# A change to a kernel

A Trainium2 kernel in raw Bass. Each change is traced through the code before it is run; then its result is given, and at the end why.

## The inputs

The reference program's inputs, by name, type and shape:

~~~text
x: float32 [3125, 128]
src: int32 [50000]
dst: int32 [50000]
edge_attr_128: float32 [50000, 128]
edge_type_6: int32 [50000]
node_type_3: int32 [3125]
L0_gnn_Wk: float32 [2, 3, 128, 128]
L0_gnn_Wq: float32 [2, 3, 128, 128]
L0_gnn_Wv: float32 [2, 3, 128, 128]
L0_gnn_Wa: float32 [2, 3, 128, 128]
L0_gnn_W_att: float32 [2, 4, 6, 32, 32]
L0_gnn_W_msg: float32 [2, 4, 6, 32, 32]
L0_gnn_pri: float32 [2, 4, 6]
L0_gnn_skip: float32 [2, 3]
L0_gnn_ln_g: float32 [2, 128]
L0_gnn_ln_b: float32 [2, 128]
L0_gnn_agg_w: float32 [2]
L0_gnn_agg_g: float32 [128]
L0_gnn_agg_b: float32 [128]
L1_gnn_Wq: float32 [128, 128]
L1_gnn_bq: float32 [128]
L1_gnn_Wk: float32 [128, 128]
L1_gnn_bk: float32 [128]
L1_gnn_Wv: float32 [128, 128]
L1_gnn_bv: float32 [128]
L1_gnn_Wo: float32 [128, 128]
L1_gnn_bo: float32 [128]
L1_gnn_Wc: float32 [128, 8]
L1_gnn_bc: float32 [8]
L1_gnn_W1: float32 [128, 512]
L1_gnn_b1: float32 [512]
L1_gnn_W2: float32 [512, 128]
L1_gnn_b2: float32 [128]
L1_gnn_g1: float32 [128]
L1_gnn_be1: float32 [128]
L1_gnn_g2: float32 [128]
L1_gnn_be2: float32 [128]
~~~

## The kernel

This version passes the check below. Parts that the changes do not touch are left out, as marked.

~~~python
import math
from contextlib import ExitStack
import numpy as np
import concourse.bass as bass
from concourse import mybir
from concourse.alu_op_type import AluOpType as ALU
F32 = mybir.dt.float32
BF16 = mybir.dt.bfloat16
I32 = mybir.dt.int32
ACT = mybir.ActivationFunctionType
X = mybir.AxisListType.X
P = 128
# ... lines 13 to 29 left out
QUADS = TILES // QUAD
# ... lines 31 to 49 left out
REAL = -(-EDGES // P)
# ... lines 51 to 57 left out
def edges_below(n, side):
    f = math.sqrt(min(n, NODES) / NODES)
    return EDGES * f + side * SIGMAS * math.sqrt(EDGES * f * (1.0 - f))
# ... lines 61 to 106 left out
STEP_LIST, QUAD_STEPS = make_steps()
# ... lines 108 to 265 left out
def count_inversions(nc, g):
    with Phase(nc, "order") as p:
        made, summed = p.sem("made"), p.sem("summed")
# ... lines 269 to 273 left out
        with p.block() as block:
            @block.vector
            def _(dve):
# ... lines 277 to 283 left out
                dve.wait_ge(summed, 1)
                ch(v.tensor_copy(g.unordered[:], total[0:1, 0:1]))
            @block.tensor
            def _(pe):
# ... lines 288 to 290 left out
                mm.then_inc(summed, 1)
# ... lines 292 to 326 left out
def count_keys(nc, g, groups, before, name):
# ... lines 328 to 330 left out
    with Phase(nc, name) as p:
# ... lines 332 to 334 left out
        summed = [p.sem(f"summed{h}") for h in range(2)]
# ... lines 336 to 338 left out
        with p.block() as block:
            @block.vector
            def _(dve):
                nc.vector.memset(before[:, 0:1], 0.0).then_inc(zeroed, 1)
                with dve.Fori(0, pairs) as i:
                    for h in range(2):
                        dve.wait_ge(summed[h], i)
# ... lines 346 to 355 left out
            def _(pe):
                with pe.Fori(0, pairs) as i:
                    for h in range(2):
                        pe.wait_ge(kept[h], i)
                        pe.wait_ge(marked[h], i + 1)
                        nc.tensor.matmul(tot[h][:, 0:CT * G], g.ones_bf[:], oh[:, h].rearrange("p t g -> p (t g)"),
                                         start=True, stop=True).then_inc(summed[h], 1)
            @block.scalar
            def _(act):
                with act.Fori(0, pairs) as i:
                    for h in range(2):
                        act.wait_ge(summed[h], i + 1)
# ... lines 368 to 370 left out
def count_blocks(nc, g, starts, name):
    G, CT = BLOCKS, 2 * CH
    pairs = TILES // (2 * CT)
    with Phase(nc, name) as p:
# ... lines 375 to 379 left out
        summed = [p.sem(f"summed{h}") for h in range(2)]
        made, cleared = p.sem("made"), p.sem("cleared")
        with p.block() as block:
            @block.vector
            def _(dve):
                v, ch = nc.vector, Chain(dve, made)
                v.memset(zeros[:], 0.0).then_inc(cleared, 1)
                with dve.Fori(0, pairs) as i:
                    for h in range(2):
                        dve.wait_ge(summed[h], i)
                        v.tensor_tensor(oh[:, h], spread(g.keys[:, bass.ds((i * 2 + h) * CT, CT)], 2, G),
                                        spread(g.iota[:, 0:G], 1, CT), ALU.is_equal).then_inc(marked[h], 1)
                for h in range(2):
                    dve.wait_ge(summed[h], pairs)
# ... lines 394 to 398 left out
            def _(pe):
                pe.wait_ge(cleared, 1)
                nc.tensor.matmul(sums[:, 0:CT * G], zeros[:, 0:P], zeros[:], start=True, stop=True)
                with pe.Fori(0, pairs) as i:
                    for h in range(2):
                        pe.wait_ge(marked[h], i + 1)
                        nc.tensor.matmul(sums[:, 0:CT * G], g.ones_bf[:], oh[:, h].rearrange("p t g -> p (t g)"),
                                         start=False, stop=True, skip_group_check=True).then_inc(summed[h], 1)
def place_keys(nc, g, groups, before, name, records_to=None, positions=None, edge_attributes=False):
# ... lines 408 to 918 left out
class OneHots:
# ... lines 920 to 938 left out
    def expand(self, pe, n, h, banks, parts):
        words = path_words(self.nc, pe, self.g.tab_dst, n, QUAD, QUAD)
        for k, (_, _, node, slot) in enumerate(words):
            for a in range(3):
                mm = self.nc.tensor.matmul(flat(banks[:, bass.ds(slot, 1), :]), self.oht[:, h, k * P:(k + 1) * P],
                                           flat(parts[:, bass.ds(node, 1), a, :]), start=False, stop=True, skip_group_check=True)
        return mm
# ... lines 946 to 948 left out
def gather_scores(nc, g, heads, with_values, tab, idx, near, name):
    H = heads
    W = 2 * D if with_values else D
    with Phase(nc, name) as p:
# ... lines 953 to 960 left out
        indexed, multiplied, scored, summed, cleared, turn = (
            p.sem(n) for n in ("indexed", "multiplied", "scored", "summed", "cleared", "turn"))
# ... lines 963 to 966 left out
        with p.block() as block:
# ... lines 968 to 1005 left out
            def _(pe):
                pe.wait_ge(cleared, 1)
                ones.turn(pe, 0, 0).then_inc(ones.flipped, 1)
                def quad(i, j, parity):
# ... lines 1010 to 1017 left out
                    ones.expand(pe, n, parity, near_rows, near).then_inc(multiplied, 1)
# ... lines 1019 to 1022 left out
            def _(dve):
# ... lines 1024 to 1027 left out
                def quad(i, j, parity):
# ... lines 1029 to 1035 left out
                    wait(dve, summed, m - 1)
# ... lines 1037 to 1043 left out
                    v.tensor_reduce(g.score[:, bass.ds(m * QUAD, QUAD), 0:H],
                                    prod[:, half].rearrange("p t (h d) -> p t h d", h=H), X, ALU.add).then_inc(summed, 1)
                quad_laps(dve, quad)
                dve.wait_ge(summed, QUADS)
# ... lines 1048 to 1213 left out
def aggregate(nc, g, table, name, weighted):
    width = D if weighted else MSG
    with Phase(nc, name) as p:
# ... lines 1217 to 1232 left out
        with p.block() as block:
# ... lines 1234 to 1265 left out
            else:
                @block.gpsimd
                def _(pool):
                    def weigh(i, j, steps):
                        pool.wait_ge(landed[j], i * 16 + 16)
                        rows = ring[:, j].rearrange("p t (h d) -> p t h d", h=HEADS0)
                        w = g.score[:, bass.ds((i * RING + j) * CH, CH), 0:HEADS0]
                        nc.gpsimd.tensor_tensor(rows, rows, spread(w, 3, D // HEADS0), ALU.mult)\
                            .then_inc(ready, 1)
                    laps(pool, weigh, tail=False, peel=False)
# ... lines 1276 to 1323 left out
def make_plan(tables):
# ... lines 1325 to 1327 left out
    soften = weigh = adding = half0 = half1 = 0
    for k, grp in enumerate(GROUPS_OF):
# ... lines 1330 to 1333 left out
        weigh = max(u + 5, weigh)
        weighed = {}
        for i, (q, _, _) in enumerate(grp.parts()):
            put(weigh + i, "weigh", k, i)
            weighed[q] = weigh + i
        weigh += len(grp.parts())
# ... lines 1340 to 1354 left out
    return {u: sorted(stages, key=lambda stage: stage[0] not in ("heat", "sum", "weigh")) for u, stages in at.items()}
# ... lines 1356 to 1388 left out
def edge_chunks(half, before=0):
# ... lines 1390 to 1419 left out
        before, after = p.sb("before", [P, TILES], I32), p.sb("after", [P, TILES], I32)
# ... lines 1421 to 1505 left out
def stream_layer(nc, g, w, layer, x, y, tab_in, tab_out):
# ... lines 1507 to 1511 left out
    with Phase(nc, f"stream{layer}") as p:
# ... lines 1513 to 1549 left out
        marked, flipped, copied, expanded, scored, summed = (
            p.sem(n) for n in ("marked", "flipped", "copied", "expanded", "scored", "summed"))
# ... lines 1552 to 1561 left out
        tiles_of = lambda q: range(q * QUAD, min(q * QUAD + QUAD, REAL))
        filled = lambda q: 16 * sum(len(tiles_of(c)) for c in range(q, QUADS, SLOTS))
# ... lines 1564 to 1567 left out
        with p.block() as block:
            @block.gpsimd
            def _(pool):
                for q in reversed(range(QUADS)):
                    if q + SLOTS < QUADS:
                        pool.wait_ge(added, QUAD_ITEMS[q + SLOTS])
                    for t in tiles_of(q):
# ... lines 1575 to 1578 left out
            def _(pe):
# ... lines 1580 to 1587 left out
                def expand(q, t):
                    at, blocks = t % QUAD, range(FIRST[t], LAST[t] + 1)
                    for b in blocks:
                        k = STEP_AT[t, b] - QUAD_STEPS[q][0]
                        for a in range(3):
                            mm = t_.matmul(near_rows[place(q) % 2][:, at, :], oht[:, place(q) % sheets, k * P:(k + 1) * P], g.q_parts[:, b, a, :],
                                           start=(b == blocks[0] and a == 0), stop=(b == blocks[-1] and a == 2))
                    if t == tiles_of(q)[-1]:
                        mm.then_inc(expanded, 1)
                def stage(name, k, i=0):
# ... lines 1598 to 1600 left out
                    if name == "scores":
                        pe.wait_ge(summed, place(grp.lo // QUAD) + 1)
# ... lines 1603 to 1668 left out
                def side(u):
                    for s in plan.get(u, ()):
                        stage(*s)
# ... lines 1672 to 1678 left out
                for n in range(QUADS + 1):
                    q = QUADS - 1 - n
                    for j in range(4):
                        if n < QUADS and j < len(tiles_of(q)):
# ... lines 1683 to 1688 left out
                            expand(q, tiles_of(q)[j])
                        side(4 * n + j)
# ... lines 1691 to 1695 left out
                for u in range(4 * (QUADS + 1), last_slot + 1):
                    side(u)
            @block.vector
            def _(dve):
# ... lines 1700 to 1709 left out
                def multiply(q):
                    n = len(tiles_of(q))
                    at = at_ring(q * QUAD)
                    half = place(q) % 2
                    dve.wait_ge(expanded, place(q) + 1)
                    dve.wait_ge(gathered[q % SLOTS], filled(q))
                    wait(dve, summed, place(q) - 1)
                    v.tensor_tensor(prod[:, half, 0:n], ring[:, at:at + n, D:2 * D], near_rows[half][:, 0:n, :], ALU.mult)\
                        .then_inc(scored, 1)
                def reduce(q):
                    n = len(tiles_of(q))
                    dve.wait_ge(scored, place(q) + 1)
                    v.tensor_reduce(score[:, q * QUAD:q * QUAD + n, :],
                                    prod[:, place(q) % 2, 0:n].rearrange("p t (h d) -> p t h d", h=HEADS0), X, ALU.add).then_inc(summed, 1)
# ... lines 1724 to 1729 left out
                def stage(name, k, i=0):
# ... lines 1731 to 1759 left out
                    elif name == "weigh":
# ... lines 1761 to 1801 left out
                def side(u):
                    for s in plan.get(u, ()):
                        stage(*s)
# ... lines 1805 to 1813 left out
                for n in range(QUADS + 1):
                    q = QUADS - 1 - n
                    side(4 * n)
                    if n:
                        multiply(q + 1)
                    side(4 * n + 1)
                    if n:
                        reduce(q + 1)
                    side(4 * n + 2)
                    if tables and q >= 2:
                        mark(q - 2)
                    side(4 * n + 3)
                for u in range(4 * (QUADS + 1), last_slot + 1):
                    side(u)
# ... lines 1828 to 1831 left out
            def _(act):
# ... lines 1833 to 1904 left out
                def side(u):
                    for a in plan.get(u, ()):
                        stage(*a)
# ... lines 1908 to 1916 left out
                act.wait_ge(ready, 3)
                act.wait_ge(chain, 2)
                if tables:
                    keep_turned(QUADS - 1)
                for n in range(QUADS + 1):
                    side(4 * n)
                    if tables and n + 1 < QUADS:
                        keep_turned(QUADS - 2 - n)
                    for j in range(1, 4):
                        side(4 * n + j)
                        if not tables and j % 2:
                            for c in edge_chunks(2 * n + j // 2):
                                keep_edges(c)
                for u in range(4 * (QUADS + 1), last_slot + 1):
                    side(u)
                if tables:
                    act.wait_ge(tab_sent, BLOCKS * 16)
                else:
                    for j in range(2):
                        act.wait_ge(rows_out[j], 32 * (QUADS // 2))
            @block.sync
            def _(sp):
                for q in reversed(range(QUADS)):
                    n, seq = QUAD_STEPS[q][1], place(q)
                    marks = oh[:, OH_AT[q]:OH_AT[q] + n, :].rearrange("p k e -> p (k e)")
                    sheet = oht[:, seq % sheets, 0:n * P]
                    if tables:
                        sp.wait_ge(marked, seq + 1)
                        wait(sp, oh_sent[seq % 4], 16 * (seq // 4))
                        sp.dma_start(g.by_edge_marks[q, :, 0:n * P], marks).then_inc(oh_sent[seq % 4], 16)
                        sp.wait_ge(copied, seq + 1)
                        sp.dma_start(g.by_node_marks[q, :, 0:n * P], sheet).then_inc(oht_sent[seq % 2], 16)
                    else:
                        for half in range(2):
                            for c in edge_chunks(2 * (seq + EDGES_AHEAD) + half, 2 * EDGES_AHEAD if seq == 0 and half == 0 else 0):
                                wait(sp, edge_summed, c - EDGE_SLOTS + 1)
                                sp.dma_start(edges[:, c % EDGE_SLOTS], g.ins["edge_attr"][:, c * QUAD * P:(c + 1) * QUAD * P])\
                                    .then_inc(edges_in[c % EDGE_SLOTS], 16)
                        wait(sp, expanded, seq - 2)
                        sp.dma_start(sheet, g.by_node_marks[q, :, 0:n * P]).then_inc(oht_in[seq % 3], 16)
                        if OH_OLD[q] is not None:
                            sp.wait_ge(heated, QUAD_ITEMS[OH_OLD[q]])
                        wait(sp, oh_in[seq % 4], 16 * (seq // 4))
                        sp.dma_start(marks, g.by_edge_marks[q, :, 0:n * P]).then_inc(oh_in[seq % 4], 16)
                if tables:
                    for j in range(4):
                        sp.wait_ge(oh_sent[j], 16 * len(range(j, QUADS, 4)))
                    for j in range(2):
                        sp.wait_ge(oht_sent[j], 16 * len(range(j, QUADS, 2)))
HALVES = 2
SOFTEN1 = (("scores", 0), ("ends", 1), ("back", 2), ("raise", 3), ("probs", 4))
SHEETS = 3
BIASES = 4
OH_LATE = 2
MSG_SLOTS = 6
KEY_TILES = 16
# ... lines 1973 to 1979 stand in the diff
def chunk_of(q):
    return KEY_CHUNKS - 1 - q * QUAD // KEY_TILES
def key_stages():
    at = {}
    for c in range(KEYS_FIRST, KEY_CHUNKS):
        first, n = key_chunk(c)
        m = place((first + n - 1) // QUAD)
        at.setdefault(m - KEYS_AHEAD, []).append(("mark_keys", c))
        at.setdefault(m - KEYS_AHEAD + 1, []).append(("place_keys", c))
    return at
def make_attention_plan():
    at = {}
    def put(u, *stage):
        at.setdefault(u, []).append(stage)
    soften = adding = 0
    divided_at = {}
    for k, grp in enumerate(GROUPS_OF):
        u = max(4 * (place(grp.lo // QUAD) + 1) + 2, soften)
        for name, d in SOFTEN1:
            for h in range(HALVES):
                put(u + d + h, name, k, h)
        put(u + 6, "part", k, 0)
        soften = u + 6
        for i, (b, q, _, _) in enumerate(grp.items()):
            adding = max(adding, u + 7)
            put(adding, "sum", k, i)
            adding += 1
            if ITEM_AT[k, i] + 1 == BLOCK_ITEMS[b]:
                put(adding, "divide", BLOCKS - 1 - b, 0)
                divided_at[b] = adding
    for k, i, _, q, _, _ in ITEM_LIST:
        for later in range(QUADS):
            if OH_OLD[later] is not None and q >= OH_OLD[later]:
                assert place(GROUPS_OF[k].lo // QUAD) <= place(later) + OH_LATE
    for q in range(QUADS):
        assert divided_at[FIRST[q * QUAD]] < SEND_FROM + 4 * place(q)
    return {u: sorted(stages, key=lambda stage: stage[0] != "sum") for u, stages in at.items()}
def attention(nc, g, w):
    plan = make_attention_plan()
    last_slot = max(max(plan), SEND_FROM + 4 * QUADS + 7)
    keys_at = key_stages()
    with Phase(nc, "attend") as p:
        space = p.sb("ring", [P, ASK_SLOTS * QUAD * D])
        ring = space[:].rearrange("p (t d) -> p t d", d=D)
        sent = space[:, 0:MSG_SLOTS * QUAD * MSG].rearrange("p (s t d) -> p s t d", s=MSG_SLOTS, t=QUAD)
        oh = p.sb("oh", [P, OH_RING, P], BF16)
        oht = p.sb("oht", [P, SHEETS, WIDEST * P], BF16)
        score = p.sb("score", [P, HALVES, TILES, HEADS0])
        spare, used = g.layer_weights[:, BLOCKS * D:], [0]
        def room(space, n):
            used[0] += n
            return space[:, used[0] - n:used[0]]
        prod = room(spare, 2 * QUAD * D).rearrange("p (a t d) -> p a t d", a=2, t=QUAD)
        fw, bw, expo = (room(spare, HALVES * P).rearrange("p (h e) -> p h e", h=HALVES) for _ in range(3))
        left = room(spare, MOST * HEADS1).rearrange("p (t h) -> p t h", h=HEADS1)
        key_pos = room(spare, KEY_TILES * BLOCKS)
# ... lines 2036 to 2055 left out
        vals = [p.ps(f"vals{h}", [P, QUAD, P]) for h in range(2)]
# ... lines 2057 to 2060 left out
        scattered = [p.sem(f"scattered{s}") for s in range(MSG_SLOTS)]
        bias_in = [p.sem(f"bias_in{j}") for j in range(BIASES)]
        expanded, scored, summed, ready, chain, begun, cleared = (
            p.sem(n) for n in ("expanded", "scored", "summed", "ready", "chain", "begun", "cleared"))
# ... lines 2065 to 2069 left out
        tiles_of = lambda q: range(q * QUAD, min(q * QUAD + QUAD, REAL))
        filled = lambda q: 16 * sum(len(tiles_of(c)) for c in range(q, QUADS, ASK_SLOTS))
        left_from = lambda m: 16 * sum(len(tiles_of(QUADS - 1 - n)) for n in range(m % MSG_SLOTS, m, MSG_SLOTS))
        at_ring = lambda t: t % (ASK_SLOTS * QUAD)
        with p.block() as block:
            @block.gpsimd
            def _(pool):
                for q in reversed(range(QUADS)):
                    if q + ASK_SLOTS < QUADS:
                        pool.wait_ge(scored, place(q + ASK_SLOTS) + 1)
                    for t in tiles_of(q):
# ... lines 2081 to 2084 left out
                for m in range(QUADS):
                    q = QUADS - 1 - m
                    slot = m % MSG_SLOTS
# ... lines 2088 to 2090 left out
                    for t in tiles_of(q):
# ... lines 2092 to 2094 left out
                for slot in range(MSG_SLOTS):
                    pool.wait_ge(scattered[slot], left_from(slot + -(-(QUADS - slot) // MSG_SLOTS) * MSG_SLOTS))
            @block.sync
            def _(sp):
# ... lines 2099 to 2105 left out
                for seq in range(2 * QUADS):
                    q = QUADS - 1 - seq % QUADS
                    n = QUAD_STEPS[q][1]
                    wait(sp, expanded, seq - SHEETS + 1)
                    sp.dma_start(oht[:, seq % SHEETS, 0:n * P], g.by_node_marks[q, :, 0:n * P]).then_inc(oht_in[seq % SHEETS], 16)
                    for k, grp in enumerate(GROUPS_OF):
                        if seq == max(place(grp.lo // QUAD) - 2, 0):
# ... lines 2113 to 2116 left out
                    if 3 <= seq < 3 + ZERO_PIECES:
                        at = slice((seq - 3) * ZERO_ROWS, (seq - 2) * ZERO_ROWS)
                        sp.dma_start(to_clear[:, at, :], spread(g.zeros[:], 1, ZERO_ROWS)).then_inc(cleared, 16)
                    if OH_LATE <= seq < QUADS + OH_LATE:
                        late = seq - OH_LATE
# ... lines 2122 to 2129 left out
            def _(pe):
                t_ = nc.tensor
                def expand(seq, q, t, rows, parts):
                    at, blocks = t % QUAD, range(FIRST[t], LAST[t] + 1)
                    for b in blocks:
                        k = STEP_AT[t, b] - QUAD_STEPS[q][0]
                        for a in range(3):
                            mm = t_.matmul(rows[:, at, :], oht[:, seq % SHEETS, k * P:(k + 1) * P], parts[:, b, a, :],
                                           start=(b == blocks[0] and a == 0), stop=(b == blocks[-1] and a == 2))
                    if t == tiles_of(q)[-1]:
                        mm.then_inc(expanded, 1)
                def count_keys_above(c):
                    first, n = key_chunk(c)
                    to = near_rows[c % 2].rearrange("p t d -> p (t d)")[:, 0:n * BLOCKS]
                    pe.wait_ge(keys_marked, c + 1)
                    wait(pe, placed, c - 1)
                    if c >= KEYS_FIRST:
                        pe.wait_ge(scored, QUADS)
                    t_.matmul(to, g.tri_bf[:], key_oh[:, 0:n * BLOCKS], start=True, stop=False)
                    of = KEY_CHUNKS - 1 - c
                    for a in range(2):
                        mm = t_.matmul(to, g.ident_bf[0:KEY_CHUNKS, of:of + 1].to_broadcast([KEY_CHUNKS, P]),
                                       base_parts[:, a, :, 0:n].rearrange("c g t -> c t g"), start=False, stop=(a == 1))
                    mm.then_inc(counted, 1)
                def stage(name, k, h):
                    if name in ("scores", "ends", "back", "probs"):
                        grp, j = GROUPS_OF[k], HALVES * k + h
                        R, T = grp.rows, grp.tiles
                    if name == "scores":
                        pe.wait_ge(summed, place(grp.lo // QUAD) + 1)
                        wait(pe, lowered, j - HALVES + 1)
                        wait(pe, kept_p, j - HALVES + 1)
                        pe.wait_ge(bias_in[k % BIASES], 16 * HALVES * (k // BIASES + 1))
                        t_.matmul(soft[h][0:R, 0:P], score[:, h, grp.lo:grp.hi + 1, :].rearrange("p t h -> p (t h)"), scale,
                                  start=True, stop=False)
                        t_.matmul(soft[h][0:R, 0:P], g.ident[0:R, 0:R], bias[0:R, k % BIASES, h, :], start=False, stop=True)\
                            .then_inc(turned_s, 1)
                    elif name == "ends":
                        pe.wait_ge(ended, 2 * j + 2)
                        at = soft[h][0:WAYS, P:P + T]
                        t_.matmul(at, w.head_of[0:R, 0], picks[0:R, h, 0, 0:T], start=True, stop=False)
                        t_.matmul(at, w.head_of[0:R, 1], picks[0:R, h, 1, 0:T], start=False, stop=True).then_inc(picked, 1)
                    elif name == "back":
                        pe.wait_ge(carried, j + 1)
                        for a in range(2):
                            mm = t_.matmul(soft[h][0:R, P + (1 + a) * MOST:P + (1 + a) * MOST + T], w.of_head[:, a, 0:R], car[:, h, 0:T],
                                           start=True, stop=True)
                        mm.then_inc(returned, 1)
                    elif name == "probs":
                        pe.wait_ge(raised, j + 1)
                        t_.transpose(soft[h][:, 2 * P:2 * P + R], expo[0:R, h, :], g.ident[0:R, 0:R]).then_inc(turned_p, 1)
                    elif name == "sum":
                        i = h
                        b, q, t0, t1 = GROUPS_OF[k].items()[i]
                        n, c = ITEM_AT[k, i], BLOCKS - 1 - b
                        first, final = n == BLOCK_STARTS[b], n + 1 == BLOCK_ITEMS[b]
                        if first:
                            wait(pe, divided, c - 1)
                        pe.wait_ge(parted, k + 1)
                        pe.wait_ge(oh_in[place(q) % 4], 16 * (place(q) // 4 + 1))
                        for t in range(t0, t1 + 1):
                            marks = oh[:, OH_AT[q] + STEP_AT[t, b] - QUAD_STEPS[q][0], :]
                            mm = t_.matmul(dens[c % 2][:, 0:3 * HEADS1], marks,
                                           probs_parts[:, k % 2, t - GROUPS_OF[k].lo].rearrange("p a h -> p (a h)"),
                                           start=(first and t == t0), stop=(final and t == t1))
                        mm.then_inc(added, 1)
                def side(u):
                    for s in plan.get(u, ()):
                        stage(*s)
                pe.wait_ge(ready, 3)
# ... lines 2200 to 2223 stand in the diff
                            count_keys_above(c)
            @block.vector
            def _(dve):
                v, ch = nc.vector, Chain(dve, chain)
                def multiply(q):
                    n = len(tiles_of(q))
                    at = at_ring(q * QUAD)
                    half = place(q) % 2
                    dve.wait_ge(expanded, place(q) + 1)
                    dve.wait_ge(gathered[q % ASK_SLOTS], filled(q))
                    wait(dve, summed, place(q) - 1)
                    v.tensor_tensor(prod[:, half, 0:n], ring[:, at:at + n, :], near_rows[half][:, 0:n, :], ALU.mult).then_inc(scored, 1)
                def reduce(q):
                    n, half = len(tiles_of(q)), place(q) % 2
                    dve.wait_ge(scored, place(q) + 1)
                    v.tensor_reduce(score[:, :, q * QUAD:q * QUAD + n, :].rearrange("p a t h -> p t a h"),
                                    prod[:, half, 0:n].rearrange("p t (a h d) -> p t a h d", a=HALVES, h=HEADS0), X, ALU.add)\
                        .then_inc(summed, 1)
                def scan(R, k, h, starts):
                    m = w.mask[0:R, k]
                    ch.later(v.tensor_tensor_scan(out=fw[0:R, h], data0=m[:, 0:P], data1=soft[h][0:R, 0:P], initial=starts[0],
                                                  op0=ALU.add, op1=ALU.max))
                    ch(v.tensor_tensor_scan(out=bw[0:R, h, ::-1], data0=m[:, P:0:-1], data1=soft[h][0:R, 0:P][:, ::-1], initial=starts[1],
                                            op0=ALU.add, op1=ALU.max))
                def mark_keys(c):
                    first, n = key_chunk(c)
                    wait(dve, counted, c)
                    wait(dve, placed, c)
                    v.tensor_tensor(key_oh[:, 0:n * BLOCKS].rearrange("p (t g) -> p t g", g=BLOCKS),
                                    spread(keys[:, first:first + n], 2, BLOCKS), spread(g.iota[:, 0:BLOCKS], 1, n), ALU.is_equal)\
                        .then_inc(keys_marked, 1)
                def keep_places(c):
                    first, n = key_chunk(c)
                    to = key_pos[:, 0:n * BLOCKS]
                    dve.wait_ge(counted, c + 1)
                    dve.wait_ge(keys_marked, c + 1)
                    ch(v.tensor_tensor(to, near_rows[c % 2].rearrange("p t d -> p (t d)")[:, 0:n * BLOCKS], key_oh[:, 0:n * BLOCKS],
                                       ALU.mult))
                    ch(v.tensor_reduce(key_sum[:, 0:n], to.rearrange("p (t g) -> p t g", g=BLOCKS), X, ALU.add))
                    v.tensor_copy(g.pos[:, first:first + n], key_sum[:, 0:n]).then_inc(placed, 1)
                def weigh(m):
                    q, slot = QUADS - 1 - m, m % MSG_SLOTS
                    n = len(tiles_of(q))
                    dve.wait_ge(expanded, QUADS + m + 1)
                    wait(dve, scattered[slot], left_from(m))
                    v.tensor_tensor(sent[:, slot, 0:n, 0:D].rearrange("p t (h d) -> p t h d", h=HEADS1),
                                    vals[m % 2][:, 0:n, :].rearrange("p t (h d) -> p t h d", h=HEADS1),
                                    spread(g.probs[:, q * QUAD:q * QUAD + n, :], 3, D // HEADS1), ALU.mult).then_inc(weighed, 1)
                def stage(name, k, h):
                    if name in ("scores", "ends", "back", "part"):
                        grp, j = GROUPS_OF[k], HALVES * k + h
                        R, T = grp.rows, grp.tiles
                        tile_of = w.tile_of[0:R, 0:T]
                    if name == "scores":
                        dve.wait_ge(turned_s, j + 1)
                        scan(R, k, h, (-BIG, -BIG))
# ... lines 2280 to 2285 left out
                        v.tensor_tensor_scan(out=car[:, h, 1:1 + T], data0=w.all[:, k, 0:T], data1=soft[h][0:WAYS, P:P + T], initial=-BIG,
                                             op0=ALU.add, op1=ALU.max).then_inc(carried, 1)
                    elif name == "back":
                        dve.wait_ge(returned, j + 1)
                        for a, one in enumerate((tile_of, tile_of[:, ::-1])):
                            ch.later(v.tensor_tensor(chosen[0:R, h, a, 0:T], soft[h][0:R, P + (1 + a) * MOST:P + (1 + a) * MOST + T], one,
                                                     ALU.mult))
                        ch.sync()
                        ch(v.tensor_reduce(carry[0:R, h, :], chosen[0:R, h, :, 0:T], X, ALU.add))
                        scan(R, k, h, (carry[0:R, h, 0:1], carry[0:R, h, 1:2]))
                        ch(v.tensor_tensor(fw[0:R, h], fw[0:R, h], bw[0:R, h], ALU.max))
                        ch(v.tensor_tensor(fw[0:R, h], soft[h][0:R, 0:P], fw[0:R, h], ALU.subtract))
                        v.tensor_tensor(fw[0:R, h], fw[0:R, h], w.only[0:R, k, :], ALU.add).then_inc(lowered, 1)
                    elif name == "part":
                        dve.wait_ge(kept_p, HALVES * (k + 1))
                        if k >= 2:
                            dve.wait_ge(added, ITEMS_TO[k - 2])
                        of = probs[:, k % 2, 0:T]
                        part = lambda a: probs_parts[:, k % 2, 0:T, a, :]
                        ch(v.tensor_scalar(part(0), of, 1.0, None, ALU.mult))
                        ch(v.tensor_tensor(left[:, 0:T], of, part(0), ALU.subtract))
                        ch(v.tensor_scalar(part(1), left[:, 0:T], 1.0, None, ALU.mult))
                        if k and grp.hi >= GROUPS_OF[k - 1].lo:
                            t0 = GROUPS_OF[k - 1].lo
                            both = g.probs[:, t0:grp.hi + 1, :]
                            ch.later(v.tensor_tensor(both, both, probs[:, k % 2, t0 - grp.lo:T], ALU.add))
                        ch.later(v.tensor_tensor(part(2), left[:, 0:T], part(1), ALU.subtract))
                        ch.sync()
                        v.tensor_scalar(den[:, 2, 0:1], den[:, 2, 0:1], 1.0, None, ALU.mult).then_inc(parted, 1)
                    elif name == "divide":
                        b = BLOCKS - 1 - k
                        dve.wait_ge(added, BLOCK_ITEMS[b])
                        ch(v.tensor_reduce(den[:, 0], dens[k % 2][:, 0:3 * HEADS1].rearrange("p (a h) -> p h a", a=3), X, ALU.add))
                        ch(v.tensor_scalar(den[:, 0], den[:, 0], 0.5, None, ALU.max))
                        ch(v.reciprocal(den[:, 1], den[:, 0]))
                        ch(v.tensor_tensor(value[:, 0].rearrange("p (h d) -> p h d", h=HEADS1),
                                           g.xa[:, b].rearrange("p (h d) -> p h d", h=HEADS1), spread(den[:, 1], 2, D // HEADS1), ALU.mult))
                        part = lambda a: g.v_parts[:, b:b + 1, a, :]
                        ch(v.tensor_scalar(part(0), value[:], 1.0, None, ALU.mult))
                        ch(v.tensor_tensor(rest[:], value[:], part(0), ALU.subtract))
                        ch(v.tensor_scalar(part(1), rest[:], 1.0, None, ALU.mult))
                        v.tensor_tensor(part(2), rest[:], part(1), ALU.subtract).then_inc(divided, 1)
                def side(u):
                    for s in plan.get(u, ()):
                        stage(*s)
                v.memset(car[:, :, 0:1], -BIG).then_inc(ready, 1)
                v.memset(den[:, 2], 1.0).then_inc(ready, 1)
                ch.later(v.tensor_scalar(scale, g.ident[:], float(D // HEADS1) ** -0.5, None, ALU.mult))
                ch(v.tensor_single_scalar(g.number[:], g.src_idx[:], 7, ALU.arith_shift_right))
                ch.later(v.tensor_copy(keys[:], g.number[:]))
                ch(v.tensor_copy(g.src[:], g.src_idx[:]))
                dve.wait_ge(begun, 16 * 3)
                ch(v.scalar_tensor_tensor(starts[:], g.iota[0:KEY_CHUNKS, 0:BLOCKS], float(SRC_ROWS), starts[:], ALU.mult, ALU.subtract))
                ch(v.tensor_tensor(base, base, spread(starts[:], 2, KEY_TILES), ALU.add))
                ch(v.tensor_scalar(base_parts[:, 0], base, 1.0, None, ALU.mult))
                v.tensor_tensor(base_parts[:, 1], base, base_parts[:, 0], ALU.subtract).then_inc(ready, 1)
                dve.wait_ge(ready, 3)
# ... lines 2343 to 2349 stand in the diff
                        multiply(q + 1)
                    side(4 * n + 1)
                    if n:
# ... lines 2353 to 2370 stand in the diff
            @block.scalar
            def _(act):
                s = nc.scalar
                def stage(name, k, h):
                    grp, j = GROUPS_OF[k], HALVES * k + h
                    R, T = grp.rows, grp.tiles
                    if name == "raise":
                        act.wait_ge(lowered, j + 1)
                        wait(act, turned_p, j - HALVES + 1)
                        s.activation(expo[0:R, h], fw[0:R, h], ACT.Exp).then_inc(raised, 1)
                    elif name == "probs":
                        new = min(T, GROUPS_OF[k - 1].lo - grp.lo) if k else T
                        at = slice(h * HEADS0, (h + 1) * HEADS0)
                        act.wait_ge(turned_p, j + 1)
                        wait(act, parted, k - 1)
                        turned = soft[h][:, 2 * P:2 * P + R].rearrange("p (t h) -> p t h", h=HEADS0)
                        s.copy(g.probs[:, grp.lo:grp.lo + new, at], turned[:, 0:new])
                        s.copy(probs[:, k % 2, 0:T, at], turned).then_inc(kept_p, 1)
                def side(u):
                    for a in plan.get(u, ()):
                        if a[0] in ("raise", "probs"):
                            stage(*a)
                def name_rows(m):
                    q, slot = QUADS - 1 - m, m % MSG_SLOTS
                    n = len(tiles_of(q))
                    wait(act, scattered[slot], left_from(m))
                    s.copy(sent[:, slot, 0:n, D], g.src[:, q * QUAD:q * QUAD + n]).then_inc(named, 1)
                act.wait_ge(ready, 3)
# ... lines 2399 to 2408 stand in the diff
    y = g.xa
    plan = {}
    for n in range(BLOCKS):
        for name, d in CLOSE:
            plan.setdefault(4 * n + d, []).append((name, n))
    last_slot = max(plan)
    parts = [(j * SRC_TILES // 4, (j + 1) * SRC_TILES // 4) for j in range(4)]
    store_every = 5
    stores = BLOCKS // store_every
    with Phase(nc, "finish") as p:
        msgs = p.sb("msgs", [P, LOADED_BLOCKS, SRC_TILES, MSG])
        loc = p.sb("loc", [P, 2, SRC_TILES])
        hot = p.sb("hot", [P, 2, SRC_TILES, P])
        agg, aggt, normed, normt = (p.sb(n, [P, 2, D]) for n in ("agg", "aggt", "normed", "normt"))
        hid = p.sb("hid", [P, 2, 4, P])
        parts_of, mv, std = p.sb("parts_of", [P, 2, 6]), p.sb("mv", [P, 2, 2]), p.sb("std", [P, 2, 2])
        eps = p.sb("eps", [P, 1])
        sums, node, wide = ([p.ps(f"{n}{h}", [P, 512]) for h in range(2)] for n in ("sums", "node", "wide"))
        loaded = [p.sem(f"loaded{j}") for j in range(LOADED_BLOCKS)]
        chain, ready, placed, marked, summed, taken, turned_a, kept_a, projected, measured, rooted, normal, turned_n, kept_n, opened, risen, \
            closed, updated, stored = (p.sem(n) for n in (
                "chain", "ready", "placed", "marked", "summed", "taken", "turned_a", "kept_a", "projected", "measured", "rooted", "normal",
                "turned_n", "kept_n", "opened", "risen", "closed", "updated", "stored"))
        with p.block() as block:
            @block.sync
            def _(sp):
                rows = g.messages.rearrange("(b p t) m -> b p (t m)", b=BLOCKS, t=SRC_TILES)
                def store(i):
                    at = slice(i * store_every, (i + 1) * store_every)
                    sp.wait_ge(updated, (i + 1) * store_every)
                    sp.dma_start(out[:, at.start * D:at.stop * D], flat(y[:, at, :])).then_inc(stored, 16)
                for n in range(BLOCKS):
                    wait(sp, summed, n - LOADED_BLOCKS + 1)
                    sp.dma_start(msgs[:, n % LOADED_BLOCKS].rearrange("p t m -> p (t m)"), rows[n]).then_inc(loaded[n % LOADED_BLOCKS], 16)
                    if n >= 2 * store_every and n % store_every == 0:
                        store(n // store_every - 2)
                for i in range((BLOCKS - 1) // store_every - 1, stores):
                    store(i)
                sp.wait_ge(stored, 16 * stores)
            @block.vector
            def _(dve):
                v, ch = nc.vector, Chain(dve, chain)
                def mark(n):
                    of, h = n % LOADED_BLOCKS, n % 2
                    dve.wait_ge(loaded[of], 16 * (n // LOADED_BLOCKS + 1))
                    wait(dve, marked, n - 1)
                    v.tensor_scalar(loc[:, h], msgs[:, of, :, D], float(n * P), None, ALU.subtract).then_inc(placed, 1)
                    dve.wait_ge(placed, n + 1)
                    wait(dve, summed, n - 1)
                    v.tensor_tensor(hot[:, h], spread(loc[:, h], 2, P), spread(g.iota[:], 1, SRC_TILES), ALU.is_equal).then_inc(marked, 1)
                def stage(name, n):
                    h = n % 2
                    if name == "project":
                        dve.wait_ge(projected, n + 1)
                        ch(v.tensor_tensor(g.xb[:, n, :], node[h][:, P:2 * P], g.xb[:, n, :], ALU.add))
                        ch(v.bn_stats(parts_of[:, h], g.xb[:, n, :]))
                        v.bn_aggr(mv[:, h], parts_of[:, h]).then_inc(measured, 1)
# ... lines 2466 to 2491 left out
            def _(pe):
# ... lines 2493 to 2516 left out
                for n in range(BLOCKS):
# ... lines 2518 to 2520 left out
                    for j, (first, end) in enumerate(parts):
# ... lines 2522 to 2524 left out
                        if j == 3:
                            mm.then_inc(summed, 1)
# ... lines 2527 to 2532 left out
            def _(act):
                s = nc.scalar
                def stage(name, n):
                    h = n % 2
                    if name == "take":
                        act.wait_ge(summed, n + 1)
# ... lines 2539 to 2624 left out
def plain_tables(nc, g, x, whole_values=False):
    with Phase(nc, "tab2w" if whole_values else "tab2") as p:
# ... lines 2627 to 2633 left out
        with p.block() as block:
            @block.vector
            def _(dve):
# ... lines 2637 to 2640 left out
                def keep(n):
# ... lines 2642 to 2649 left out
                    if not whole_values:
                        split(nc, dve, ch, g.v_parts, at, qkv[:, :, 2 * D:3 * D], rest[:])
# ... lines 2652 to 2690 left out
def scatter_messages(nc, g):
    with Phase(nc, "msg") as p:
# ... lines 2693 to 2703 left out
        with p.block() as block:
            @block.tensor
            def _(pe):
                pe.wait_ge(cleared, 1)
                ones.turn(pe, 0, 0).then_inc(ones.flipped, 1)
                def quad(i, j, parity):
# ... lines 2710 to 2717 left out
                    ones.expand(pe, n, parity, value_rows, g.v_parts).then_inc(multiplied, 1)
# ... lines 2719 to 2950 left out
    with nc.sbuf_tensor("before", [P, 1 + LO * TILES], F32) as before:
# ... lines 2952 to 2991 left out
def any_attention(nc, g, out):
# ... lines 2993 to 3005 left out
    with ExitStack() as stack:
# ... lines 3007 to 3010 left out
        with nc.sbuf_tensor("q_parts_any1", [P, BLOCKS, 3, D], BF16) as g.q_parts, nc.sbuf_tensor("v_parts", [P, BLOCKS, 3, D], BF16) as g.v_parts:
# ... lines 3012 to 3022 left out
def window_attention(nc, g, out):
# ... lines 3024 to 3026 left out
    with nc.sbuf_tensor("q_parts_window1", [P, BLOCKS, 3, D], BF16) as g.q_parts:
        plain_tables(nc, g, g.xa, whole_values=True)
        with nc.sbuf_tensor("v_parts_w", [P, BLOCKS, 3, D], BF16) as g.v_parts, \
# ... lines 3030 to 3147 left out
~~~

## The check

Each version is built for the chip and then run in the instruction-level simulator with its race detector on. The run must end, and the outputs must be finite and agree with the reference within bounds. A version can fail by a data race, a semaphore race, a deadlock, NaN or inf, wrong values, a read of memory that it has not written, or a refusal by the build. The simulator fills memory that was never written with NaN and refuses most reads of bytes that still belong to an earlier tile. The race detector takes semaphore waits and drains, with what follows from them, as order. Queue order serves between TensorE's matmuls and transposes, except in the row-tile case below; on another engine it does not order a compute instruction's write after an earlier compute instruction's read, whatever the distance. It also counts as data races, when nothing orders them, two engines on one PSUM bank and 32-partition quadrant, reads included; two matmuls from different row tiles of one tiling mode into one bank and quadrant; and two Pool instructions in which different Q7 cores both read or both write the same 16 partitions, the cores being counted from each operand's start partition. A wait on an engine's compute instruction covers its earlier compute instructions. Most reads of SBUF or PSUM bytes last written under another tensor's name are refused, padding included.

## Change 1, to the kernel above

~~~diff
--- before.py
+++ after.py
@@ -1973,7 +1973,7 @@
 KEY_CHUNKS = -(-TILES // KEY_TILES)
 KEYS_FIRST = 2
 KEYS_AHEAD = 6
-SEND_FROM = 4 * (QUADS + 1)
+SEND_FROM = 4 * QUADS
 def key_chunk(c):
     first = (KEY_CHUNKS - 1 - c) * KEY_TILES
     return first, min(first + KEY_TILES, TILES) - first
@@ -2200,24 +2200,23 @@
                 for c in range(KEYS_FIRST):
                     count_keys_above(c)
                 pe.wait_ge(placed, KEYS_FIRST)
-                for n in range(QUADS + 1):
+                for n in range(QUADS):
                     q = QUADS - 1 - n
                     for j in range(4):
-                        if n < QUADS and j < len(tiles_of(q)):
+                        if j < len(tiles_of(q)):
                             if j == 0:
                                 pe.wait_ge(oht_in[n % SHEETS], 16 * (n // SHEETS + 1))
                                 wait(pe, scored, n - 1)
                             expand(n, q, tiles_of(q)[j], near_rows[n % 2], g.q_parts)
                         side(4 * n + j)
-                pe.wait_ge(summed, QUADS)
                 for m in range(QUADS):
                     q, seq = QUADS - 1 - m, QUADS + m
                     pe.wait_ge(oht_in[seq % SHEETS], 16 * (seq // SHEETS + 1))
                     pe.wait_ge(divided, BLOCKS - FIRST[q * QUAD])
                     wait(pe, weighed, m - 1)
+                    for t in tiles_of(q):
+                        expand(seq, q, t, vals[m % 2], g.v_parts)
                     for j in range(4):
-                        if j < len(tiles_of(q)):
-                            expand(seq, q, tiles_of(q)[j], vals[m % 2], g.v_parts)
                         side(SEND_FROM + 4 * m + j)
                     for name, c in keys_at.get(m, ()):
                         if name == "place_keys":
@@ -2343,7 +2342,7 @@
                 for c in range(KEYS_FIRST):
                     mark_keys(c)
                     keep_places(c)
-                for n in range(QUADS + 1):
+                for n in range(QUADS):
                     q = QUADS - 1 - n
                     side(4 * n)
                     if n:
@@ -2353,18 +2352,19 @@
                         reduce(q + 1)
                     side(4 * n + 2)
                     side(4 * n + 3)
+                multiply(0)
                 dve.wait_ge(scored, QUADS)
                 v.memset(sent[:, :, :, D + 1:MSG], 0.0).then_inc(padded, 1)
-                for m in range(QUADS + 1):
+                for m in range(QUADS):
+                    weigh(m)
+                    if m == 0:
+                        reduce(0)
                     side(SEND_FROM + 4 * m)
-                    if m:
-                        weigh(m - 1)
-                    side(SEND_FROM + 4 * m + 1)
                     for name, c in keys_at.get(m, ()):
                         if name == "mark_keys":
                             mark_keys(c)
-                    side(SEND_FROM + 4 * m + 2)
-                    side(SEND_FROM + 4 * m + 3)
+                    for j in range(1, 4):
+                        side(SEND_FROM + 4 * m + j)
                     for name, c in keys_at.get(m - 1, ()):
                         if name == "place_keys":
                             keep_places(c)
@@ -2399,10 +2399,13 @@
                 for u in range(SEND_FROM):
                     side(u)
                 act.wait_ge(padded, 1)
+                for m in range(MSG_SLOTS):
+                    name_rows(m)
                 for m in range(QUADS):
-                    name_rows(m)
                     for j in range(4):
                         side(SEND_FROM + 4 * m + j)
+                    if m + MSG_SLOTS < QUADS:
+                        name_rows(m + MSG_SLOTS)
 LOADED_BLOCKS = 3
 CLOSE = (("take", 4), ("turn_sums", 5), ("project", 6), ("root", 7), ("normalise", 8), ("turn_normed", 9), ("open", 10), ("close", 12))
 def finish_blocks(nc, g, out):
~~~

### Trace

1. The diff in order.
   - `SEND_FROM` drops from 4*(QUADS+1) to 4*QUADS. This shifts `last_slot`, one plan assertion and every side slot of the send pass.
   - PE: the score loop runs QUADS trips. `pe.wait_ge(summed, QUADS)` goes. The value `expand` calls (`vals[m % 2]`, `expanded`) now all precede the four sides of trip m.
   - DVE, first loop: QUADS trips, then `multiply(0)` (`prod`, `near_rows`, `scored`).
   - DVE, send loop: QUADS trips, `weigh(m)` first, `reduce(0)` after `weigh(0)`, and the key calls interleaved differently.
   - ACT: six `name_rows` up front, then `name_rows(m + MSG_SLOTS)` after the sides of m (`sent` column D, `scattered`, `named`).

2. Is any side slot run twice or skipped? The first loops of PE and DVE cover 0..4*QUADS-1, and ACT's `range(SEND_FROM)` covers the same. The send loops cover 4*QUADS..8*QUADS-1 on all three engines. DVE formerly ran four slots more. The assertion puts `divided_at[FIRST[0]]` below SEND_FROM + 4*(QUADS-1), and with FIRST[0] the lowest block, its divide follows the last softmax part and the last sum. No planned stage should fall past the shortened loop.

3. Does the last group's "scores" get its data? For place QUADS-1, u is at least 4*QUADS+2, which is SEND_FROM+2: trip m=0, j=2. PE there executes `pe.wait_ge(summed, QUADS)` inside the stage. DVE reaches `reduce(0)` after `multiply(0)`, the memset and `weigh(0)`. `weigh(0)` needs `expanded` at QUADS+1, which PE posts before any side of m=0. The chain is PE expand, `weigh(0)`, `reduce(0)`, PE scores; it has no cycle. For place QUADS-2, u is at least 4*QUADS-2, and DVE runs `reduce(1)` at n=QUADS-1 before side 4n+2, as before.

4. Can PE block at `divided` in trip m? It needs BLOCKS-FIRST[q*QUAD]. The assertion places that divide at a slot strictly below SEND_FROM+4m. Before `weigh(m)` DVE has run every slot below SEND_FROM+4m, and PE and ACT have done the same before their trip m. At m=0 these are slots up to 4*QUADS-1; at a middle m, up to SEND_FROM+4m-1. `weigh(m)` waits only on the expand of trip m and on scatter m-6. This holds.

5. Would the smaller SEND_FROM trip the assertion at build? Block FIRST[q*QUAD] finishes with a group whose sums start about 13 slots after 4*place(grp.lo // QUAD), plus backlog. The limit leaves 4*QUADS slots beyond 4*place(q), four fewer than before. The constants and the group list are left out. The printed lines show no sign of a backlog that large, though a residue of doubt remains.

6. Does `multiply(0)` meet its inputs? It waits `expanded` QUADS, `gathered` and `summed` QUADS-2. PE posts QUADS at the end of its first loop, `reduce(2)` posts QUADS-2, and Pool's gather of quad 0 needs only an earlier `scored`. The `prod` half it overwrites was last read by `reduce(2)`, covered by that `summed` wait. `reduce(0)` then waits `scored` QUADS.

7. What did the removed `summed` wait protect? PE's next writes go to `vals`, allocated apart from `near_rows`, so they do not touch the bank `multiply(0)` may still read. The only send-pass writer of `near_rows` is `count_keys_above(c)` with c >= 2, which has its own `pe.wait_ge(scored, QUADS)`. `prod` is not written again. `score` is read only after the stage's own wait. `vals[m % 2]` is guarded by `weighed` m-1: at m=2 it needs 1, so `weigh(0)` has read bank 0. Nothing is left uncovered.

8. `sent` lies over `ring`. Could a message write meet a gather or a multiply? `dve.wait_ge(scored, QUADS)` comes after `multiply(0)` and before the pad memset and `weigh(0)`. The multiplies waited for all gathers. ACT waits `padded` 1, which follows that. Then ACT writes column D, the memset columns D+1 on, and `weigh` 0:D: disjoint bytes. For m=0..5 `left_from(m)` is an empty sum, so the six early namings overwrite nothing in flight. Naming 6 waits for slot 0's first scatter in full, as does `weigh(6)`.

9. Can ACT's early naming lock the softmax? `name_rows(6)` now precedes the sides of m=1. It needs scatter 0, hence `weigh(0)`, `named`, the chunk's positions and probably `cleared`. `weigh(0)` depends on slots below SEND_FROM only. At middle m, scatter m needs `weigh(m)`, whose chain uses ACT slots up to SEND_FROM+4m-1, already run. `named` reached m+1 long before. Pool's own scatter waits are left out. Zeroing comes from SP at seq 3 on, and its piece count is left out too; a count running past the whole score pass would matter, and no line shows one.

10. Keys. With "mark" at key x, DVE marks in trip x, PE counts at the end of trip x+1, and DVE keeps in trip x+2. Before PE's count the mark exists: DVE's trip x needs PE's expand x only. DVE's `weigh(x+2)` needs PE's trip x+2, reachable once the count is done; the count needs an older `placed`, since later chunks lie four trips apart. The last place key is at most QUADS-6, so the keep falls by trip QUADS-5, inside the shortened loop. Quad m's positions are kept around trip m-4, ahead of the scatter that naming m+6 needs.

11. SP and `oht`. For seq=QUADS PE asks at slot 4*QUADS instead of after slot 4*QUADS+3. SP must first have passed the `oh` reload for late=QUADS-3. For any n < QUADS the same relation already holds: slot 4n needs late n-3 passed. The change extends that pattern to QUADS, QUADS+1 and QUADS+2, with four slots of slack gone. The reload's wait lies in left-out lines, so the tail case cannot be counted; the printed pattern raises no cycle.

12. `weigh(m)` reads `g.probs` of quad q. Is it final? The divide of block FIRST[q*QUAD] needs every tile of that block summed, so the groups holding q's tiles have passed "part" on DVE, after `kept_p` and after the overlap add that `ch.sync()` covers. Its `vals` operand is its only PSUM tensor, with an SBUF output, which the Trainium skill's PSUM page allows VectorE.

13. Semaphores touched keep one producer each with rising thresholds; no clear is added.

14. Weighing. No certain fault appears. The riskiest new access is PE starting the value pass while DVE still multiplies quad 0, closed by separate `vals` banks and by `pe.wait_ge(scored, QUADS)` in `count_keys_above`. The remaining danger is lost slack, either in the divide assertion or in SP's reload order. The forecast is a pass.

Verdict before the run: it passes the check (chance of passing: 82 in 100).

### Result

The version passed the check. It also gave the right result on a Trainium2 chip.

## Why change 1 passed

A near version deadlocked:

~~~text
DeadlockException: Deadlock detected!
simulate(): machine quiescent with 8 timeline(s) still parked — deadlock:
  Core 0: DVE waits for PE, PE waits for DVE.
  The program has branches, so an instruction said to be still to come may never run.
  Core 0: DVE is stuck at I-79135 (TensorTensor, kernel.py:2268): attend_expanded (Sem124) is 98 and must be >= 99. PE I-74810 (Matmult, kernel.py:2137) would add 1, but comes 7 instructions after I-74803, where PE is stuck; 97 more instructions would add to it.
[cut]
~~~

From that version to this one:

~~~diff
--- before.py
+++ after.py
@@ -2215,7 +2215,7 @@
                     pe.wait_ge(divided, BLOCKS - FIRST[q * QUAD])
                     wait(pe, weighed, m - 1)
+                    for t in tiles_of(q):
+                        expand(seq, q, t, vals[m % 2], g.v_parts)
                     for j in range(4):
-                        if j < len(tiles_of(q)):
-                            expand(seq, q, tiles_of(q)[j], vals[m % 2], g.v_parts)
                         side(SEND_FROM + 4 * m + j)
                     for name, c in keys_at.get(m, ()):
~~~

The easiest place to break is the first trip of the send pass. DVE runs `weigh(m)` and only then, at m=0, `reduce(0)`. `weigh(0)` waits `dve.wait_ge(expanded, QUADS + m + 1)`. PE's "scores" for a group ending at quad 0 can fall at `SEND_FROM + 2` and waits `pe.wait_ge(summed, place(grp.lo // QUAD) + 1)`, that is QUADS, which only `reduce(0)` completes. PE must therefore post `expanded` for the whole quad before that side. `for t in tiles_of(q): expand(...)` ahead of the side loop does this, because `expand` increments only at `tiles_of(q)[-1]`.

The near version had one `expand` before each side for as long as the quad had tiles left. Its message has DVE stuck with `attend_expanded` at 98, needing 99. One increment plus 97 more are to come, so the total is 196 = 2*QUADS, QUADS is 98, and the stuck instruction belongs to `weigh(0)`. PE I-74803 is stuck 7 instructions before I-74810, which would add the increment. The message does not name PE's semaphore; likely it is "sum" at `SEND_FROM + 1` waiting for `parted`, while the "part" stage that raises it sits behind `weigh(0)`. The rule comes from the code and the message: each engine's wait stood ahead of the instruction the other needed.

The trace in hindsight. The forecast was right. Step 3 has the deciding fact: it names "PE expand, `weigh(0)`, `reduce(0)`, PE scores" and rests on `expanded` reaching QUADS+1 before any side of m=0.

Step 10 is false in "DVE's trip x needs PE's expand x only". Before `mark_keys`, DVE also runs `side(SEND_FROM + 4 * m)`, whose stages can wait on PE, and `mark_keys` itself waits on `counted` and `placed`. PE runs its sides of the same trip before `count_keys_above`, so the conclusion survives.

Steps 5, 9 and 11 left doubts on left-out lines: the divide assertion, the zeroing with Pool's waits, and SP's reload. The build and the completed run settle them for this configuration.

To carry over. When a reduction is moved behind a consumer that waits on another engine's next pass, check that the other engine posts that pass's increment before any interleaved stage that waits for the reduction or for any other stage behind that consumer.
